# A change to a kernel

A Trainium2 kernel in Tile. Each change is traced through the code before it is run; then its result is given, and at the end why.

## The inputs

From the reference program:

~~~python
kernel_name = 'mk_recurrent_d1_jaxref_r4_d0d26a'
~~~

The reference program's inputs, by name, type and shape:

~~~text
L0_attn_x: float32 [16, 512, 256]
L0_attn_v_w: float32 [256, 256]
L0_attn_v_b: float32 [256]
L0_attn_out_w: float32 [256, 256]
L0_attn_out_b: float32 [256]
L0_attn_qmod_w: float32 [256, 16]
L0_attn_qmod_b: float32 [16]
L0_attn_kmod_w: float32 [256, 16]
L0_attn_kmod_b: float32 [16]
L0_attn_gate_w: float32 [256, 256]
L0_attn_gate_b: float32 [256]
L0_attn_mod_w: float32 [256, 128]
L0_attn_mod_b: float32 [128]
L0_attn_mod_basis: float32 [8, 16, 16]
L0_attn_freqs: float32 [16, 16, 8, 2]
L0_attn_amps: float32 [16, 16, 8]
L0_attn_phases: float32 [16, 16, 8]
L0_attn_cq_w: float32 [256, 128]
L0_attn_ck_w: float32 [256, 128]
L0_attn_ffn_w1: float32 [256, 1024]
L0_attn_ffn_b1: float32 [1024]
L0_attn_ffn_w2: float32 [1024, 256]
L0_attn_ffn_b2: float32 [256]
L0_attn_ln1_g: float32 [256]
L0_attn_ln1_b: float32 [256]
L0_attn_ln2_g: float32 [256]
L0_attn_ln2_b: float32 [256]
L0_ffn_w_gate: float32 [704, 256]
L0_ffn_w_up: float32 [704, 256]
L0_ffn_w_down: float32 [256, 704]
~~~

## The kernel

This version passes the check below. Parts that the changes do not touch are left out, as marked.

~~~python
import math
from contextlib import ExitStack
import numpy as np
import concourse.bass as bass
import concourse.tile as tile
from concourse import mybir
from concourse.masks import make_identity
from concourse._compat import with_exitstack
F32 = mybir.dt.float32
I32 = mybir.dt.int32
F32R = mybir.dt.float32r
AF = mybir.ActivationFunctionType
ALU = mybir.AluOpType
AX = mybir.AxisListType
PSUM = bass.MemoryType.PSUM
DRAM = bass.MemoryType.DRAM
B, S, D = 16, 512, 256
H, M, W, R = 16, 16, 8, 8
HD = D // H
I_FF = 704
D_FF = 4 * D
ALPHA, MIX, STEP_A = 3.0, 0.15, 6.0
P = 128
NT = S // P
NC = D // P
CR = 8
SLOT = 32
VS = HD + 1
KS = 4 * CR + 4
KM = KS + 2
RV = 640
NEG = -1.0e30
LN_EPS = 1e-5
ROUND = 12582912.0
TURN = 6.283185
LEVEL = 6291456.0
EXPONENT = 0x7F800000
UNDER = 1.0 + 2.0**-22
@with_exitstack
def tile_block(ctx: ExitStack, tc: tile.TileContext, a: dict, pos: bass.AP, win: bass.AP, out: bass.AP):
    nc = tc.nc
    in_order = mybir.DependencyInfo(mybir.DependencyClass.NoSync, mybir.DependencyReason.DATA)
    class InOrder:
        def __init__(self, engine, fixed):
            self.engine, self.fixed, self.last = engine, fixed, None
        def follow(self, i):
            if self.fixed:
                if self.last is not None:
                    tc.add_manual_dep(i.ins, self.last.name, in_order, reason="order of an engine")
                self.last = i.ins
            return i
        def __getattr__(self, name):
            op = getattr(self.engine, name)
            return lambda *args, **kw: self.follow(op(*args, **kw))
    pe, dve = InOrder(nc.tensor, True), InOrder(nc.vector, False)
    def row_to_partitions(pool, src, n, name, eng=None):
        t = pool.tile([P, n], F32, name=name, tag=name)
        (eng or nc.sync).dma_start(out=t, in_=src.partition_broadcast(P))
        return t
    keep = ctx.enter_context(tc.tile_pool(name="keep", bufs=1))
    dram = ctx.enter_context(tc.tile_pool(name="scratch", bufs=1, space=DRAM))
    rstd = [keep.tile([P, NT], F32, name=f"rs{b}", tag=f"rs{b}") for b in range(B)]
    nmr = [keep.tile([P, NT], F32, name=f"nmr{b}", tag=f"nmr{b}") for b in range(B)]
    ident = keep.tile([P, P], F32, name="ident", tag="ident")
    make_identity(nc, ident)
    mhalf = keep.tile([P, NT], F32, name="mhalf", tag="mhalf")
    nc.gpsimd.memset(mhalf, -0.5)
    rv = dram.tile([B, H, RV], F32, name="rv", tag="rv")
    sb = ctx.enter_context(tc.tile_pool(name="sb", bufs=1))
    ps_m = ctx.enter_context(tc.tile_pool(name="ps_m", bufs=1, space=PSUM))
    ps_s = ctx.enter_context(tc.tile_pool(name="ps_s", bufs=1, space=PSUM))
    ps_c = ctx.enter_context(tc.tile_pool(name="ps_c", bufs=1, space=PSUM))
    ps = ctx.enter_context(tc.tile_pool(name="ps", bufs=3, space=PSUM))
    def load_x(b, t=None):
        if t is None:
            t = sb.tile([P, NT, D + 2], F32, name=f"x_{b}", tag="x", bufs=2)
        nc.sync.dma_start(out=t[:, :, :D], in_=a["x"][b].rearrange("(t p) d -> p t d", p=P))
        return t
    def statistics(mv, src):
        st = sb.tile([P, nc.vector.BN_STATS_DIM], F32, name="st", tag="st", bufs=2)
        dve.bn_stats(st, src)
        dve.bn_aggr(mv, st)
    def inverse_deviation(rs, var):
        nc.gpsimd.tensor_scalar(rs, var, LN_EPS, None, ALU.add)
        nc.gpsimd.tensor_tensor(rs, rs, mhalf[:, : rs.shape[1]], ALU.pow)
    def statistics_of(b, x):
        for t in range(NT):
            statistics(x[:, t, D : D + 2], x[:, t, :D])
        inverse_deviation(rstd[b], x[:, :, D + 1])
        nc.gpsimd.tensor_scalar(nmr[b], x[:, :, D], -1.0, None, ALU.mult)
        nc.gpsimd.tensor_tensor(nmr[b], nmr[b], rstd[b], ALU.mult)
    def layernorm(src, mean, rs, gain, bias):
        dve.scalar_tensor_tensor(src, src, mean, gain, ALU.subtract, ALU.mult)
        dve.scalar_tensor_tensor(src, src, rs, bias, ALU.mult, ALU.add)
    x_first = load_x(0)
    FR = 2 * 32 + H
    pos_sb = sb.tile([FR, S], F32, name="pos_sb", tag="ct0")
    fr = sb.tile([FR, M * W], F32, name="fr", tag="xqT")
    fr2 = sb.tile([H, M * W, 2], F32, name="fr2", tag="sl", bufs=2)
# ... lines 100 to 105 left out
    wq = keep.tile([P, NC, P], F32, name="wq", tag="wq")
    wk = keep.tile([P, NC, P], F32, name="wk", tag="wk")
    wm = keep.tile([P, NC, 64], F32, name="wm", tag="wm")
    m_bias = keep.tile([64, 1], F32, name="m_bias", tag="m_bias")
    wv = keep.tile([P, NC, D], F32, name="wv", tag="wv")
    wo = keep.tile([P, NC, D], F32, name="wo", tag="wo")
# ... lines 112 to 115 left out
    for at, name in ((0, "qmod"), (32, "kmod")):
# ... lines 117 to 119 left out
    NF = D_FF // P
    w1 = keep.tile([P, NC, D_FF], F32, name="w1", tag="w1")
    w2 = keep.tile([P, NF, D], F32, name="w2", tag="w2")
    fb1 = keep.tile([P, NF], F32, name="fb1", tag="fb1")
    sums = keep.tile([P, P], F32R, name="sums", tag="sums")
    rows = keep.tile([P, 3, D], F32R, name="rows", tag="rows")
    NI = (I_FF + P - 1) // P
    i_rows = [min(P, I_FF - i * P) for i in range(NI)]
    wgT = keep.tile([P, NC, I_FF], F32, name="wgT", tag="wgT")
    wuT = keep.tile([P, NC, I_FF], F32, name="wuT", tag="wuT")
    wdT = keep.tile([P, NI, D], F32, name="wdT", tag="wdT")
    v_aug = [keep.tile([P, NT, H, VS], F32, name=f"va{i}", tag=f"va{i}") for i in range(2)]
    def fp4_stages(dst, src, n, width):
        nb = width // 16
        widest = 2 * D if width <= 2 * D else I_FF
        def temporary(name, columns):
            return sb.tile([P, widest // columns], F32, name=f"{name}{widest}", tag=f"{name}{widest}")[
                :n, : width // columns
            ]
        amax, scale, inv = (temporary(x, 16) for x in ("amax", "scale", "inv"))
        def blocks(t):
            return t.rearrange("p (n k) -> p n k", k=16)
        def per_block(t):
            return t.unsqueeze(2).to_broadcast([n, nb, 16])
        dve.tensor_reduce(amax, blocks(src), AX.X, ALU.max, apply_absolute_value=True)
        dve.tensor_scalar(inv, amax, UNDER / 6.0, UNDER * 1e-12, ALU.mult, ALU.max)
        dve.reciprocal(inv, inv)
        nc.gpsimd.tensor_tensor(blocks(dst), blocks(src), per_block(inv), ALU.mult)
        nc.gpsimd.tensor_scalar(scale, amax, 1.0 / 6.0, 1e-12, ALU.mult, ALU.max)
        yield
        m = sb.tile([P, I_FF], F32, name="m", tag="m")[:n, :width]
        dve.tensor_scalar(m.bitcast(I32), dst.bitcast(I32), EXPONENT, None, ALU.bitwise_and)
        dve.tensor_scalar(m, m, 1.0, LEVEL, ALU.max, ALU.mult)
        yield
        dve.tensor_tensor(dst, dst, m, ALU.add)
        yield
        dve.tensor_tensor(dst, dst, m, ALU.subtract)
        nc.gpsimd.tensor_tensor(blocks(dst), blocks(dst), per_block(scale), ALU.mult)
    def fp4(dst, src, n, width):
        for _ in fp4_stages(dst, src, n, width):
            pass
    def bank(name):
        return ps.tile([P, 512], F32, name=name, tag="mm")
    mm = pe.matmul
    def turn(dst, src, one=ident):
        pe.transpose(dst, src, one)
    mask = sb.tile([P, S], F32, name="mask", tag="mask")
# ... lines 167 to 171 left out
    q_d = [dram.tile([H, KS, S], F32, name=f"q_d{i}", tag=f"q_d{i}") for i in range(2)]
    k_d = [dram.tile([H, KM, S], F32, name=f"k_d{i}", tag=f"k_d{i}") for i in range(2)]
    units = sb.tile([2 * H, S], F32, name="units", tag="junk")
# ... lines 175 to 177 left out
        for image, at in ((q_d[i], own + 2), (k_d[i], own), (k_d[i], own + 4)):
            nc.sync.dma_start(out=image[:, at : at + 2, :], in_=units)
    cp = ps_c.tile([P, S], F32, name="cp", tag="cp")
    dve.memset(cp, 0.0)
    xns, vas, gates = {}, {}, {}
    later = []
    def caught_up():
        while later:
            later.pop(0)()
    SHARED = (((0, 0),), ((1, 0), (3, 384)), ((2, 0),))
    def biased(acc, i, lhs, rhs):
        mm(acc, sums, rows[:, i, :], start=True, stop=False)
        for c in range(len(lhs)):
            mm(acc, lhs[c], rhs[c], start=False, stop=(c == len(lhs) - 1))
    def project(b, x):
        xn = sb.tile([P, NT, D], F32, name=f"xn_{b}", tag="xn", bufs=3)
        xns[b] = xn
        for t in range(NT):
            nc.scalar.activation(
                xn[:, t, :], x[:, t, :D], AF.Identity, bias=nmr[b][:, t : t + 1], scale=rstd[b][:, t : t + 1]
            )
        xnT = sb.tile([P, NC, S], F32, name=f"xnT_{b}", tag="xnT")
        for c in range(NC):
            tp = bank(f"xtp_{b}_{c}")
            for t in range(NT):
                turn(tp[:, t * P : (t + 1) * P], xn[:, t, c * P : (c + 1) * P])
            if b == 0:
                nc.scalar.activation(xnT[:, c, :], tp, AF.Copy, accum_out=pooled_first[:, c : c + 1])
            else:
                nc.scalar.copy(xnT[:, c, :], tp)
            yield 0.43
        def halves(name, tag):
            return tuple(
                sb.tile([P, S], F32R, name=f"{name}_{half}_{b}", tag=t, bufs=n)
                for half, t, n in (("hi", "hi", 2), ("lo", tag, 1))
            )
        def split(acc, hi, lo, flip, scale, bias, places):
            step = slice(None, None, -1) if flip else slice(None)
            if bias is None:
                nc.scalar.activation(hi[:, step], acc, AF.Copy, scale=scale)
                op, by = ALU.mult, scale
            else:
                nc.scalar.activation(hi[:, step], acc, AF.Identity, bias=bias)
                op, by = ALU.add, bias
            def rest():
                dve.scalar_tensor_tensor(lo[:, step], acc, by, hi[:, step].bitcast(F32), op, ALU.subtract)
                for half, to in zip((hi, lo), places):
                    for place in to:
                        nc.sync.dma_start(out=place, in_=half.bitcast(F32))
            later.append(rest)
        def projected(w, n):
            acc = bank(f"qk_{b}_{w.name}")
            for c in range(NC):
                mm(acc[:n], w[:, c, :], xnT[:, c, :], start=(c == 0), stop=(c == NC - 1))
            return acc
        qi, ki = q_d[b % 2], k_d[b % 2]
        def content(image, *which):
            return [image[:, CR * i : CR * (i + 1), :] for i in which]
        acc = projected(wq, P)
        split(acc, *halves("q", "hT" if b > 1 else "lo"), True, MIX / math.sqrt(8.0), None, (content(qi, 0, 1), content(qi, 2, 3)))
        yield 1.71
        acc = projected(wk, P)
        split(acc, *halves("k", "lo"), False, 1.0, None, (content(ki, 0, 2), content(ki, 1, 3)))
        yield 1.71
        acc = projected(wm, 64)
        hi, lo = halves("m", "hT" if b > 1 else "lo")
        for p0, image, at, flip in ((0, qi, own, True), (32, ki, own + 2, False)):
# ... lines 245 to 247 left out
        va = v_aug[b % 2]
        vas[b] = va
        for t in range(NT):
            vp = bank(f"vp_{b}_{t}")
            biased(
                vp[:, :D], 0, [xnT[:, c, t * P : (t + 1) * P] for c in range(NC)], [wv[:, c, :] for c in range(NC)]
            )
            nc.scalar.copy(va[:, t, :, 0:HD], vp[:, :D].rearrange("p (h d) -> p h d", d=HD))
            yield 0.96
    def operands(b, g):
        qs, ks = [], []
        for pair in range(2):
            qT = sb.tile([P, S], F32R, name=f"qT_{b}_{g}_{pair}", tag="qT", bufs=4)
            kT = sb.tile([P, S], F32R, name=f"kT_{b}_{g}_{pair}", tag="kT", bufs=4)
            for i in range(2):
                h = 4 * g + 2 * pair + i
                nc.sync.dma_start(out=qT[64 * i : 64 * i + KS, :].bitcast(F32), in_=q_d[b % 2][h])
                nc.sync.dma_start(out=kT[64 * i : 64 * i + KM, :].bitcast(F32), in_=k_d[b % 2][h])
            qs.append(qT)
            ks.append(kT)
        mx = sb.tile([P, 4, NT], F32, name=f"mx_{b}_{g}", tag="mx", bufs=2)
        return qs, ks, mx
    def maxima(b, g, ops, step, pair):
        qs, ks, mx = ops
        acc = ps_m.tile([P, 2, S], F32, name=f"ms_{b}_{g}_{pair}_{step}", tag="ms")
        for t, at in SHARED[step]:
# ... lines 274 to 284 left out
        for t, at in SHARED[step]:
            n = S - t * P
            for i in range(2):
                junk = sb.tile([P, S], F32, name=f"junk_{b}_{g}_{pair}_{i}_{t}", tag="junk")
# ... lines 289 to 292 left out
    def subtracted(b, g, ops):
        qs, ks, mx = ops
        n = 4 * NT
        mp = bank(f"mp_{b}_{g}")
        turn(mp[:n, :P], mx.rearrange("p h t -> p (h t)"))
        hi = sb.tile([n, P], F32R, name=f"mhi_{b}_{g}", tag="mhi")
        lo = sb.tile([n, P], F32R, name=f"mlo_{b}_{g}", tag="mlo")
        nc.scalar.activation(hi, mp[:n, :P], AF.Copy, scale=-1.0)
        dve.scalar_tensor_tensor(lo, mp[:n, :P], -1.0, hi.bitcast(F32), ALU.mult, ALU.subtract)
        for pair in range(2):
            for i, half in enumerate((hi, lo)):
                nc.sync.dma_start(
                    out=qs[pair][KS + i :: 64, :].bitcast(F32).rearrange("h (t p) -> h t p", p=P),
                    in_=half[2 * pair * NT : 2 * (pair + 1) * NT, :].bitcast(F32),
                )
    def table_of(b, g):
        table = sb.tile([P, 4, S], F32, name=f"table_{b}_{g}", tag="table", bufs=2)
        line = rv[b, 4 * g, :]
        nc.sync.dma_start(out=table, in_=bass.AP(line.tensor, line.offset, [[1, P], [RV, 4], [1, S]]))
        return table
    def weights(b, g, ops, table, where, step, pair):
        qs, ks, mx = ops
        width = sum(S - j * P for j, at in SHARED[step])
        if pair == 0:
            pr = sb.tile([P, 4, width], F32, name=f"pr_{b}_{g}_{step}", tag=f"pr{step}", bufs=2 if step == 0 else 1)
# ... lines 318 to 320 left out
        pr = where[NT + step]
        acc = ps_s.tile([P, 2, S], F32, name=f"ws_{b}_{g}_{pair}_{step}", tag="ws")
        for j, at in SHARED[step]:
            n = S - j * P
            for i in range(2):
                p0 = 64 * i
                mm(
# ... lines 328 to 330 left out
                    start=True,
                    stop=True,
                    skip_group_check=True,
                )
        nc.scalar.activation(pr[:, 2 * pair : 2 * pair + 2, :], acc[:, :, :width], AF.Exp)
        mine = slice(2 * pair, 2 * pair + 2)
        for j, at in SHARED[step]:
            part = where[j][:, mine, :]
            nc.gpsimd.tensor_tensor(part, part, table[:, mine, j * P :], ALU.mult)
    def context(b, g, where):
        for j in range(NT):
            n = S - j * P
            for i in range(4):
                mm(
                    cp[SLOT * i : SLOT * i + VS, :n],
                    vas[b][:, j, 4 * g + i, :],
                    where[j][:, i, :],
                    start=(j == 0),
                    stop=(j == NT - 1),
                    skip_group_check=True,
                )
        ct = sb.tile([P, S], F32, name=f"ct_{b}_{g}", tag=f"ct{g}")
        nc.scalar.copy(ct[:, ::-1], cp)
        return ct
    def output(b, h, cts, half, mv):
        cTs = {}
        def normal(t):
            tp = bank(f"ctp_{b}_{t}").rearrange("p (h s) -> p h s", s=SLOT)
            for g in range(H // 4):
                turn(tp[:, 4 * g : 4 * g + 4, :].rearrange("p h s -> p (h s)"), cts[g][:, t * P : (t + 1) * P])
            rinv = sb.tile([P, H], F32, name=f"rinv_{b}_{t}", tag="rinv", bufs=2)
            dve.reciprocal(rinv, tp[:, :, HD])
            cx = sb.tile([P, H, HD], F32, name=f"cx_{b}_{t}", tag="cx", bufs=3)
            dve.tensor_tensor(cx, tp[:, :, 0:HD], rinv.unsqueeze(2).to_broadcast([P, H, HD]), ALU.mult)
            return cx.rearrange("p h d -> p (h d)")
        def turned(t, cx):
            t2 = bank(f"ct2_{b}_{t}")
            for c in range(NC):
                turn(t2[:, c * P : (c + 1) * P], cx[:, c * P : (c + 1) * P])
            cTs[t] = sb.tile([P, D], F32, name=f"cT_{b}_{t}", tag="cx", bufs=3)
            nc.scalar.copy(cTs[t], t2[:, :D])
        def product(t):
            op = bank(f"op_{b}_{t}")
            cT = cTs[t]
            biased(op[:, :D], 1, [cT[:, c * P : (c + 1) * P] for c in range(NC)], [wo[:, c, :] for c in range(NC)])
            later.append(lambda: add(t, op))
        def add(t, op):
            dve.tensor_tensor(h[:, t, :], op[:, :D], h[:, t, :], ALU.add)
            statistics(mv[:, t, :], h[:, t, :])
        first, second = 2 * half, 2 * half + 1
        cx = normal(first)
        yield 0.43
        cx2 = normal(second)
        yield 0.43
        turned(first, cx)
        yield 0.21
        turned(second, cx2)
        yield 0.21
        product(first)
        yield 0.96
        product(second)
        yield 0.96
    def normalised(b, h, half, mv):
        rs = sb.tile([P, 2], F32, name=f"rs1_{b}_{half}", tag="rs1")
        inverse_deviation(rs, mv[:, 2 * half : 2 * half + 2, 1])
        for i in range(2):
            t = 2 * half + i
            layernorm(h[:, t, :], mv[:, t, 0:1], rs[:, i : i + 1], g1, b1)
            yield
    def turned_h(b, h, half):
        hT = sb.tile([P, NC, 2 * P], F32, name=f"hT_{b}_{half}", tag="hT")
        tp = bank(f"htp_{b}_{half}")
        for c in range(NC):
            for t in range(2):
                turn(tp[:, (2 * c + t) * P : (2 * c + t + 1) * P], h[:, 2 * half + t, c * P : (c + 1) * P])
        nc.scalar.copy(hT.rearrange("p c t -> p (c t)"), tp)
        return hT
    def expand(b, half, hT):
        acts = []
        for f in range(NF):
            fp = bank(f"f1_{b}_{half}_{f}")
            for c in range(NC):
                mm(fp[:, : 2 * P], w1[:, c, f * P : (f + 1) * P], hT[:, c, :], start=(c == 0), stop=(c == NC - 1))
            act = sb.tile([P, 2 * P], F32, name=f"act_{b}_{half}_{f}", tag="act", bufs=NF + 2)
            nc.scalar.activation(act, fp[:, : 2 * P], AF.Gelu, bias=fb1[:, f : f + 1])
            acts.append(act)
        return acts
    def contract(b, h, half, acts, mv):
        def add(t, f2):
            dve.tensor_tensor(h[:, t, :], f2[:, :D], h[:, t, :], ALU.add)
            statistics(mv[:, t, :], h[:, t, :])
        for t in range(2 * half, 2 * half + 2):
            f2 = bank(f"f2_{b}_{t}")
            at = (t % 2) * P
            mm(f2[:, :D], sums, rows[:, 2, :], start=True, stop=False)
            for f in range(NF):
                mm(f2[:, :D], acts[f][:, at : at + P], w2[:, f, :], start=False, stop=(f == NF - 1))
                if f == NF - 1:
                    later.append(lambda t=t, f2=f2: add(t, f2))
                if f % 2:
                    yield 0.88
    def finish(b, h, half, mv, gated):
        for i in range(2):
            t = 2 * half + i
            rs = sb.tile([P, 1], F32, name=f"rs2_{b}_{t}", tag="rs2", bufs=2)
            inverse_deviation(rs, mv[:, t, 1:2])
            layernorm(h[:, t, :], mv[:, t, 0:1], rs, g2, b2)
            xr = sb.tile([P, D], F32, name=f"xr_{b}_{t}", tag="xr", bufs=1)
# ... lines 439 to 444 left out
    HI = I_FF // 2
    def quantised(b, t, count):
        xq = sb.tile([P, 2, D], F32, name=f"xq_{b}_{t}", tag="xq", bufs=2)
        src = xns[b][:, t : t + count, :].rearrange("p t d -> p (t d)")
        return xq, fp4_stages(xq.rearrange("p t d -> p (t d)")[:, : count * D], src, P, count * D)
    def turned_x(b, t, xq):
        xq = xq[:, t % 2, :]
        tp = bank(f"xqtp_{b}_{t}")
        for c in range(NC):
            turn(tp[:, c * P : (c + 1) * P], xq[:, c * P : (c + 1) * P])
        xqT = sb.tile([P, D], F32, name=f"xqT_{b}_{t}", tag="xqT")
        nc.scalar.copy(xqT, tp[:, :D])
        return xqT
    def hidden(b, t, xqT):
        hid = sb.tile([P, I_FF], F32, name=f"hid_{b}_{t}", tag="hid", bufs=2)
        def halves():
            for s in range(2):
                cut = slice(s * HI, (s + 1) * HI)
                if s == 1:
                    both = ps_s.tile([P, 2, S], F32, name=f"gu_{b}_{t}", tag="ws")
                    gp, up = both[:, 0, :], both[:, 1, :]
                else:
                    gp, up = bank(f"gp_{b}_{t}"), bank(f"up_{b}_{t}")
                for wT, acc in ((wgT, gp), (wuT, up)):
                    for c in range(NC):
                        mm(
                            acc[:, :HI],
                            xqT[:, c * P : (c + 1) * P],
                            wT[:, c, cut],
                            start=(c == 0),
                            stop=(c == NC - 1),
                        )
                sl = sb.tile([P, HI], F32, name=f"sl_{b}_{t}_{s}", tag="sl", bufs=2)
                nc.scalar.activation(sl, gp[:, :HI], AF.Silu)
                dve.tensor_tensor(hid[:, cut], up[:, :HI], sl, ALU.mult)
                yield
        return hid, halves(), fp4_stages(hid, hid, P, I_FF)
    def turned_hidden(b, t, hq):
        hqT = sb.tile([P, NI, P], F32, name=f"hqT_{b}_{t}", tag="hqT")
        for first, count in ((0, 4), (4, 2)):
            tp = bank(f"hqtp_{b}_{t}_{first}")
            for i in range(count):
                n = i_rows[first + i]
                turn(tp[:n, i * P : (i + 1) * P], hq[:, (first + i) * P : (first + i) * P + n])
            full = sum(i_rows[first + i] == P for i in range(count))
            nc.scalar.copy(hqT[:, first : first + full, :].rearrange("p i t -> p (i t)"), tp[:, : full * P])
            if full < count:
                n = i_rows[first + full]
                nc.scalar.copy(hqT[:n, first + full, :], tp[:n, full * P : (full + 1) * P])
        return hqT
    def gate(b, t, hqT):
        dp = bank(f"dp_{b}_{t}")
        for i in range(NI):
            n = i_rows[i]
            mm(dp[:, :D], hqT[:n, i, :], wdT[:n, i, :], start=(i == 0), stop=(i == NI - 1))
        nc.scalar.activation(gates[b][:, t, :], dp[:, :D], AF.Silu)
    class Work:
        def __init__(self, pieces):
            self.pieces, self.left = pieces, 0.0
        def spend(self, budget):
            self.left += budget
            while self.left > 0.0:
                cost = next(self.pieces, None)
                if cost is None:
                    break
                self.left -= cost
    def take(pieces, count):
        for _ in range(count):
            yield next(pieces)
    amps_rows = sb.tile([H, M * W], F32, name="amps_rows", tag="mhi")
    nc.scalar.dma_start(out=amps_rows, in_=a["amps"].rearrange("h m w -> h (m w)"))
    def early(n, name):
        return sb.tile([P, D], F32, name=name, tag="act", bufs=NF + 2)[:n]
# ... lines 518 to 520 left out
    mb = sb.tile([P, 1], F32, name="mb", tag="mb")
    basis = sb.tile([P, M], F32, name="basis", tag="basis")
    window = sb.tile([P, S], F32, name="window", tag="hT")
    zeros = sb.tile([P, 2, RV - S], F32, name="zeros", tag="mlo")
# ... lines 525 to 527 left out
    plain = sb.tile([1, 3, D], F32, name="plain", tag="pr1")
    low = sb.tile([1, 3, D], F32R, name="low", tag="hqT")
# ... lines 530 to 534 left out
    nc.scalar.copy(rows[0:1], plain)
    dve.tensor_tensor(low, plain, rows[0:1].bitcast(F32), ALU.subtract)
    nc.sync.dma_start(out=rows[1:2].bitcast(F32), in_=low.bitcast(F32))
    for t in v_aug:
        nc.gpsimd.memset(t, 1.0)
    pooled_first = sb.tile([P, NC], F32, name="pooled_first", tag="pooled_first")
    x_second = load_x(1)
    def raw_weights(name, parts):
        t = sb.tile([P, I_FF], F32, name=name, tag="hid", bufs=2)
        for to, cut, src in parts:
            nc.sync.dma_start(out=t[to, cut], in_=src)
        return t
    every = slice(0, P)
    def gate_and_up_weights():
        last, half = 5 * P, I_FF - 5 * P
        both = ((a["w_gate"], wgT), (a["w_up"], wuT))
        turning = None
        for i in range(6):
            if i < 4:
                (src, wT), first = both[i % 2], i // 2 * 2
                parts = [(every, slice(k * D, (k + 1) * D), src[(first + k) * P : (first + k + 1) * P, :]) for k in range(2)]
                places = [(wT[:, :, first * P : (first + 2) * P], 0, 2 * P)]
            elif i == 4:
                parts = [(every, slice(k * D, (k + 1) * D), both[k][0][last - P : last, :]) for k in range(2)]
                places = [(both[k][1][:, :, last - P : last], k * P, P) for k in range(2)]
            else:
                parts = [(slice(k * half, (k + 1) * half), slice(0, D), both[k][0][last:, :]) for k in range(2)]
                places = [(both[k][1][:, :, last:], k * half, half) for k in range(2)]
            width = D if i == 5 else 2 * D
            raw = raw_weights(f"raw_{i}", parts)
            fp4(raw[:, :width], raw[:, :width], P, width)
            if turning is not None:
                turn_weights(*turning)
            turning = (i, raw, width, places)
            yield 0.43
        turn_weights(*turning)
        yield 0.2
    def turn_weights(i, raw, width, places):
        tp = bank(f"wtp_{i}")
        rows_ = width // NC
        for k in range(width // D):
            for c in range(NC):
                turn(tp[:, c * rows_ + k * P : c * rows_ + (k + 1) * P], raw[:, k * D + c * P : k * D + (c + 1) * P])
        for to, at, n in places:
            nc.scalar.copy(to, tp[:, :width].rearrange("p (c n) -> p c n", c=NC)[:, :, at : at + n])
# ... lines 580 to 582 left out
    for _ in take(beginning, 5):
        caught_up()
    ops = operands(0, 0)
    def banded(name, free, pattern, base, width):
        t = sb.tile([P] + free, F32, name=name, tag=name)
        nc.gpsimd.memset(t, 1.0)
        nc.gpsimd.affine_select(
            out=t, in_=t, pattern=pattern, compare_op=ALU.is_ge, fill=0.0, base=base, channel_multiplier=1
        )
        nc.gpsimd.affine_select(
            out=t, in_=t, pattern=[[-k, n] for k, n in pattern], compare_op=ALU.is_ge, fill=0.0,
            base=width - 1 - base, channel_multiplier=-1,
        )
        return t
# ... lines 597 to 608 left out
    own_rows = sb.tile([FR, H], F32, name="own_rows", tag="mdT")
    dve.memset(own_rows, 0.0)
    for c in range(3):
        at = slice(32 * c, 32 * c + H)
        nc.scalar.copy(own_rows[at, :], ident[at, at])
        if c < 2:
            nc.scalar.copy(fr[at, :], fr2[:, :, c])
    nc.scalar.activation(pos_sb, pos_sb, AF.Copy, scale=1.0 / (2.0 * math.pi))
    frs = sb.tile([FR, H, M * W], F32, name="frs", tag="pr0", bufs=2)
# ... lines 618 to 622 left out
    amp = sb.tile([P, H, 2 * M], F32, name="amp", tag="junk")
# ... lines 624 to 633 left out
    def gate_tables(first, n, pT):
        md = bank(f"md_{first}")
        for c in range(NC):
            mm(md[:, :n], mw[:, c, :], pT[:, c, :], start=(c == 0), stop=(c == NC - 1))
        yield 0.5
        mdT = sb.tile([P, B], F32, name=f"mdT_{first}", tag="mdT")
        dve.tensor_scalar(mdT[:, :n], md[:, :n], mb, None, ALU.add)
        gp = bank(f"gl_{first}")
        for c in range(NC):
            mm(gp[:n, : H * M], pT[:, c, :], gw[c], start=(c == 0), stop=False)
        mm(gp[:n, : H * M], mdT[:, :n], mod.rearrange("p h m -> p (h m)"), start=False, stop=True)
        flat = early(n, f"gl_{first}")
        gl = flat.rearrange("b (h m) -> b h m", m=M)
        dve.tensor_tensor(flat, gp[:n, : H * M], gb[:n], ALU.add)
        mx = sb.tile([B, H], F32, name=f"gmx_{first}", tag="gmx")[:n]
        dve.tensor_reduce(mx, gl, AX.X, ALU.max)
        dve.tensor_tensor(gl, gl, mx.unsqueeze(2).to_broadcast([n, H, M]), ALU.subtract)
        nc.scalar.activation(gl, gl, AF.Exp)
        sm = sb.tile([B, H], F32, name=f"gsm_{first}", tag="gsm")[:n]
        dve.tensor_reduce(sm, gl, AX.X, ALU.add)
        dve.reciprocal(sm, sm)
        dve.tensor_tensor(gl, gl, sm.unsqueeze(2).to_broadcast([n, H, M]), ALU.mult)
        yield 0.6
        gT = bank(f"gT_{first}")
        for c in range(2):
            turn(gT[:, c * B : c * B + n], flat[:, c * P : (c + 1) * P], ident[:n, :n])
        yield 0.2
        own = early(P, f"own_{first}").rearrange("p (c n) -> p c n", c=2)
        dens = sb.tile([P, 2, S], F32, name=f"dens_{first}", tag="table", bufs=2)
        rows_ = H // 2 * n
        for c in range(2):
            mine = own[:, c, :rows_]
            dve.tensor_tensor(
                mine.rearrange("p (h b) -> p h b", b=n),
                gT[:, c * B : c * B + n].unsqueeze(1).to_broadcast([P, H // 2, n]),
                of_head.unsqueeze(2).to_broadcast([P, H // 2, n]),
                ALU.mult,
            )
            kn = bank(f"kern_{first}_{c}")
            mm(kn[:rows_], mine, kernels[:, c, :], start=True, stop=True)
            nc.scalar.activation(dens[:rows_, c, :], kn[:rows_], AF.Sigmoid, scale=STEP_A)
            dve.scalar_tensor_tensor(
                dens[:rows_, c, :], dens[:rows_, c, :], ALPHA, window[:rows_], ALU.mult, ALU.mult
            )
        nc.scalar.activation(dens[:rows_], dens[:rows_], AF.Exp)
        for c in range(2):
            nc.sync.dma_start(
                out=rv[first : first + n, c * H // 2 : (c + 1) * H // 2, 0:S].rearrange("b h u -> h b u"),
                in_=dens[:rows_, c, :],
            )
    pT_first = sb.tile([P, NC, 1], F32, name="pT_first", tag="pT_first")
    dve.tensor_scalar(pT_first[:, :, 0], pooled_first, 1.0 / S, None, ALU.mult)
    kernels = sb.tile([P, 2, S], F32, name="kernels", tag="gated", bufs=2)
# ... lines 687 to 689 left out
    rests = {}
    for k in range(H // 2 + 1):
        if k < H // 2:
            pool, tag = ((ps_m, "ms"), (ps_s, "ws"))[k % 2]
            arg = pool.tile([P, 2, S], F32, name=f"arg{k}", tag=tag)
            for e in range(2):
                mm(arg[:, e, :], frs[:, 2 * k + e, :], pos_sb, start=True, stop=True)
            rests[k] = sb.tile([P, 2, S], F32, name=f"rest{k}", tag="table", bufs=2)
# ... lines 698 to 703 left out
        if k > 0:
            k -= 1
            tag, bufs = (("pr1", 1), ("gated", 2))[k % 2]
            sines = sb.tile([P, 2, S], F32, name=f"sines{k}", tag=tag, bufs=bufs)
            nc.scalar.activation(sines, rests[k], AF.Sin, scale=-TURN)
# ... lines 709 to 714 left out
            if k % 4 == 3:
                nc.scalar.copy(kernels[:, k // 4, :], acc)
    for _ in tables:
# ... lines 718 to 723 left out
    for _ in stages:
        pass
    def down_weights():
        for c in range(NC):
# ... lines 728 to 731 left out
            for first, count in ((0, 4), (4, 2)):
                tp = bank(f"wtp_d{c}_{first}")
                for i in range(count):
                    n = i_rows[first + i]
                    turn(tp[:n, i * P : (i + 1) * P], raw[:, (first + i) * P : (first + i) * P + n])
                full = sum(i_rows[first + i] == P for i in range(count))
                cols = slice(c * P, (c + 1) * P)
                nc.scalar.copy(
                    wdT[:, first : first + full, cols], tp[:, : full * P].rearrange("p (i n) -> p i n", n=P)
                )
                if full < count:
                    n = i_rows[first + full]
                    nc.scalar.copy(wdT[:n, first + full, cols], tp[:n, full * P : (full + 1) * P])
            yield 1.3
    nc.scalar.dma_start(out=fb1, in_=a["ffn_b1"].rearrange("(c p) -> p c", p=P))
    g1 = row_to_partitions(keep, a["ln1_g"], D, "g1")
    b1 = row_to_partitions(keep, a["ln1_b"], D, "b1")
# ... lines 749 to 753 left out
    def read(b):
        statistics_of(b, seconds[b])
        spread[b] = sb.tile([P, NT, B - 1], F32, name=f"spread_{b}", tag="spread", bufs=6)
        nc.gpsimd.memset(spread[b], 0.0)
        nc.gpsimd.tensor_copy(spread[b][:, :, b - 1], rstd[b])
    def pool_of(b):
        acc = bank(f"pooled_{b}")[: B - 1]
        for t in range(NT):
            mm(acc[:, : D + 1], spread[b][:, t, :], seconds[b][:, t, : D + 1], start=(t == 0), stop=(t == NT - 1))
        shift = sb.tile([B, 1], F32, name=f"shift_{b}", tag="shift")[: B - 1]
        nc.scalar.copy(shift, acc[:, D : D + 1])
        if b == 1:
            dve.tensor_scalar(pooled, acc[:, :D], shift, None, ALU.subtract)
        else:
            dve.scalar_tensor_tensor(pooled, acc[:, :D], shift, pooled, ALU.subtract, ALU.add)
    def load_ahead(b):
        place = None
        if b % 4 > 1:
            place = (w1, w2)[b % 2].rearrange("p c n -> p (c n)")[:, : NT * (D + 2)]
            place = place.rearrange("p (t d) -> p t d", t=NT)
        seconds[b] = load_x(b, place)
    def means(first, last):
        for b in range(first, last + 1):
            if b + 2 < B:
                read(b + 2)
            pool_of(b)
            if b + 4 < B:
                load_ahead(b + 4)
            yield 1.8
    def gates_of_rest():
        tp = bank("pooled_tp")
        for c in range(NC):
            turn(tp[:, c * B : c * B + B - 1], pooled[:, c * P : (c + 1) * P], ident[: B - 1, : B - 1])
        pT = sb.tile([P, NC, B - 1], F32, name="pT", tag="pT")
        nc.scalar.activation(
            pT, tp[:, : NC * B].rearrange("p (c b) -> p c b", b=B)[:, :, : B - 1], AF.Copy, scale=1.0 / S
        )
        yield from gate_tables(1, B - 1, pT)
# ... lines 792 to 796 left out
    STEPS = 4 * B
    BURSTS = 6
    waiting, hq, cts, turned_hs, acts, coming, mv = None, None, [], {}, {}, None, None
    xqs = {0: xq}
    stages = iter(())
    dve.fixed = True
    for s in range(STEPS + NT):
        b, g = divmod(s, H // 4)
        old = b - 1
        attends, has_old = s < STEPS, b > 0
        following = divmod(s + 1, H // 4) if s + 1 < STEPS else None
        if waiting is not None:
            cts.append(context(*waiting))
            waiting = None
        down = None
        def pieces():
            nonlocal coming, mv, down
            if g == 0:
                if b + 1 < B:
                    coming = project(b + 1, x_second if b == 0 else load_x(b + 1))
                    if not has_old:
                        yield from take(coming, 2)
                if has_old:
                    mv = sb.tile([P, NT, 2], F32, name=f"mv1_{old}", tag="mv1")
                    leaving = output(old, xns[old], cts[:4], 0, mv)
                    yield from take(leaving, 4)
                    if b + 1 < B:
                        yield from take(coming, 2)
                    yield from leaving
                    if not attends:
                        yield from output(old, xns[old], cts[:4], 1, mv)
                else:
                    yield from gate_and_up
                    yield from take(coming, 2)
                    yield from down_weights()
            elif g == 1:
                if has_old and attends:
                    leaving = output(old, xns[old], cts[:4], 1, mv)
                    yield from take(leaving, 1)
                    if b + 1 < B:
                        yield from take(coming, 1)
                    yield from take(leaving, 2)
                    if b + 1 < B:
                        yield from take(coming, 1)
                    yield from leaving
                if b + 1 < B:
                    yield from take(coming, 1 if has_old else 3)
                if has_old:
                    turned_hs[0] = turned_h(old, xns[old], 0)
                    yield 0.43
                else:
                    yield from means(1, 5)
            elif has_old:
                if g == 2:
                    mv = sb.tile([P, NT, 2], F32, name=f"mv2_{old}", tag="mv2")
                    if b + 1 < B:
                        yield from coming
                down = contract(old, xns[old], g - 2, acts[g - 2], mv)
                yield from take(down, NF // 2) if g == 3 and attends else down
                if g == 2:
                    turned_hs[1] = turned_h(old, xns[old], 1)
                    yield 0.43
            else:
                if g == 2:
                    yield from coming
                yield from means(5 * g - 4, 5 * g)
                if g == 3:
                    yield from gates_of_rest()
        if attends and g == 0:
            gates[b] = sb.tile([P, NT, D], F32, name=f"gated_{b}", tag="gated", bufs=2)
        work = Work(pieces())
        budget = (4.1 if has_old else 7.5, 6.4, 10.0, 3.6 if has_old else 7.1)[g] / BURSTS
        if attends:
# ... lines 870 to 872 left out
            for i in range(BURSTS):
# ... lines 874 to 877 left out
                work.spend(budget)
            waiting = (b, g, where)
        for _ in work.pieces:
            caught_up()
# ... lines 882 to 929 left out
        pair = {1: (b, 2), 2: (b + 1, 0)}.get(g)
# ... lines 931 to 934 left out
        for _ in stages:
            pass
        for _ in norms:
            pass
_ATTN = [
# ... lines 940 to 943 left out
_INS = {f"L0_attn_{n}": n for n in _ATTN} | {f"L0_ffn_{n}": n for n in ("w_gate", "w_up", "w_down")}
def _shape_constants():
    d = np.arange(S - 1, -1, -1).astype(np.float32)
    p1 = d / np.float32(S)
    p2 = np.sign(d) * np.sqrt(d + np.float32(1e-6)) / np.float32(math.sqrt(S))
    pos = np.stack([p1, p2, np.ones_like(d)]).astype(np.float32)
    win = np.exp(-(d**2) / np.float32(2.0 * (S / 4.0) ** 2)).astype(np.float32)
    return pos, win
def kernel(**inputs):
# ... lines 953 to 956 left out
    def add(name, value):
        value = np.ascontiguousarray(value)
        arrays[f"in_{name}_dram"] = value
        return nc.dram_tensor(
            f"in_{name}_dram", value.shape, mybir.dt.from_np(value.dtype), kind="ExternalInput"
        ).ap()
# ... lines 963 to 965 left out
    out = nc.dram_tensor("out_0_dram", (B, S, D), F32, kind="ExternalOutput").ap()
# ... lines 967 to 971 left out
~~~

## The check

Each version is built for the chip and then run in the instruction-level simulator with its race detector on. The run must end, and the outputs must be finite and agree with the reference within bounds. A version can fail by a data race, a semaphore race, a deadlock, NaN or inf, wrong values, a read of memory that it has not written, or a refusal by the build. The simulator fills memory that was never written with NaN and refuses most reads of bytes that still belong to an earlier tile. Tile gives a tile its slot at its first write; tiles of one tag take their slots in the order in which the code first writes them, while other ready work may be reordered; a deadlock over slots is found when the kernel is built.

## Change 1, to the kernel above

~~~diff
--- before.py
+++ after.py
@@ -52,7 +52,7 @@
         def __getattr__(self, name):
             op = getattr(self.engine, name)
             return lambda *args, **kw: self.follow(op(*args, **kw))
-    pe, dve = InOrder(nc.tensor, True), InOrder(nc.vector, False)
+    pe, dve, act = InOrder(nc.tensor, True), InOrder(nc.vector, False), InOrder(nc.scalar, False)
     def row_to_partitions(pool, src, n, name, eng=None):
         t = pool.tile([P, n], F32, name=name, tag=name)
         (eng or nc.sync).dma_start(out=t, in_=src.partition_broadcast(P))
@@ -193,7 +193,7 @@
         xn = sb.tile([P, NT, D], F32, name=f"xn_{b}", tag="xn", bufs=3)
         xns[b] = xn
         for t in range(NT):
-            nc.scalar.activation(
+            act.activation(
                 xn[:, t, :], x[:, t, :D], AF.Identity, bias=nmr[b][:, t : t + 1], scale=rstd[b][:, t : t + 1]
             )
         xnT = sb.tile([P, NC, S], F32, name=f"xnT_{b}", tag="xnT")
@@ -202,9 +202,9 @@
             for t in range(NT):
                 turn(tp[:, t * P : (t + 1) * P], xn[:, t, c * P : (c + 1) * P])
             if b == 0:
-                nc.scalar.activation(xnT[:, c, :], tp, AF.Copy, accum_out=pooled_first[:, c : c + 1])
+                act.activation(xnT[:, c, :], tp, AF.Copy, accum_out=pooled_first[:, c : c + 1])
             else:
-                nc.scalar.copy(xnT[:, c, :], tp)
+                act.copy(xnT[:, c, :], tp)
             yield 0.43
         def halves(name, tag):
             return tuple(
@@ -214,10 +214,10 @@
         def split(acc, hi, lo, flip, scale, bias, places):
             step = slice(None, None, -1) if flip else slice(None)
             if bias is None:
-                nc.scalar.activation(hi[:, step], acc, AF.Copy, scale=scale)
+                act.activation(hi[:, step], acc, AF.Copy, scale=scale)
                 op, by = ALU.mult, scale
             else:
-                nc.scalar.activation(hi[:, step], acc, AF.Identity, bias=bias)
+                act.activation(hi[:, step], acc, AF.Identity, bias=bias)
                 op, by = ALU.add, bias
             def rest():
                 dve.scalar_tensor_tensor(lo[:, step], acc, by, hi[:, step].bitcast(F32), op, ALU.subtract)
@@ -252,7 +252,7 @@
             biased(
                 vp[:, :D], 0, [xnT[:, c, t * P : (t + 1) * P] for c in range(NC)], [wv[:, c, :] for c in range(NC)]
             )
-            nc.scalar.copy(va[:, t, :, 0:HD], vp[:, :D].rearrange("p (h d) -> p h d", d=HD))
+            act.copy(va[:, t, :, 0:HD], vp[:, :D].rearrange("p (h d) -> p h d", d=HD))
             yield 0.96
     def operands(b, g):
         qs, ks = [], []
@@ -297,7 +297,7 @@
         turn(mp[:n, :P], mx.rearrange("p h t -> p (h t)"))
         hi = sb.tile([n, P], F32R, name=f"mhi_{b}_{g}", tag="mhi")
         lo = sb.tile([n, P], F32R, name=f"mlo_{b}_{g}", tag="mlo")
-        nc.scalar.activation(hi, mp[:n, :P], AF.Copy, scale=-1.0)
+        act.activation(hi, mp[:n, :P], AF.Copy, scale=-1.0)
         dve.scalar_tensor_tensor(lo, mp[:n, :P], -1.0, hi.bitcast(F32), ALU.mult, ALU.subtract)
         for pair in range(2):
             for i, half in enumerate((hi, lo)):
@@ -332,7 +332,7 @@
                     stop=True,
                     skip_group_check=True,
                 )
-        nc.scalar.activation(pr[:, 2 * pair : 2 * pair + 2, :], acc[:, :, :width], AF.Exp)
+        act.activation(pr[:, 2 * pair : 2 * pair + 2, :], acc[:, :, :width], AF.Exp)
         mine = slice(2 * pair, 2 * pair + 2)
         for j, at in SHARED[step]:
             part = where[j][:, mine, :]
@@ -350,7 +350,7 @@
                     skip_group_check=True,
                 )
         ct = sb.tile([P, S], F32, name=f"ct_{b}_{g}", tag=f"ct{g}")
-        nc.scalar.copy(ct[:, ::-1], cp)
+        act.copy(ct[:, ::-1], cp)
         return ct
     def output(b, h, cts, half, mv):
         cTs = {}
@@ -368,7 +368,7 @@
             for c in range(NC):
                 turn(t2[:, c * P : (c + 1) * P], cx[:, c * P : (c + 1) * P])
             cTs[t] = sb.tile([P, D], F32, name=f"cT_{b}_{t}", tag="cx", bufs=3)
-            nc.scalar.copy(cTs[t], t2[:, :D])
+            act.copy(cTs[t], t2[:, :D])
         def product(t):
             op = bank(f"op_{b}_{t}")
             cT = cTs[t]
@@ -403,7 +403,7 @@
         for c in range(NC):
             for t in range(2):
                 turn(tp[:, (2 * c + t) * P : (2 * c + t + 1) * P], h[:, 2 * half + t, c * P : (c + 1) * P])
-        nc.scalar.copy(hT.rearrange("p c t -> p (c t)"), tp)
+        act.copy(hT.rearrange("p c t -> p (c t)"), tp)
         return hT
     def expand(b, half, hT):
         acts = []
@@ -411,9 +411,8 @@
             fp = bank(f"f1_{b}_{half}_{f}")
             for c in range(NC):
                 mm(fp[:, : 2 * P], w1[:, c, f * P : (f + 1) * P], hT[:, c, :], start=(c == 0), stop=(c == NC - 1))
-            act = sb.tile([P, 2 * P], F32, name=f"act_{b}_{half}_{f}", tag="act", bufs=NF + 2)
-            nc.scalar.activation(act, fp[:, : 2 * P], AF.Gelu, bias=fb1[:, f : f + 1])
-            acts.append(act)
+            acts.append(sb.tile([P, 2 * P], F32, name=f"act_{b}_{half}_{f}", tag="act", bufs=NF + 2))
+            act.activation(acts[f], fp[:, : 2 * P], AF.Gelu, bias=fb1[:, f : f + 1])
         return acts
     def contract(b, h, half, acts, mv):
         def add(t, f2):
@@ -453,7 +452,7 @@
         for c in range(NC):
             turn(tp[:, c * P : (c + 1) * P], xq[:, c * P : (c + 1) * P])
         xqT = sb.tile([P, D], F32, name=f"xqT_{b}_{t}", tag="xqT")
-        nc.scalar.copy(xqT, tp[:, :D])
+        act.copy(xqT, tp[:, :D])
         return xqT
     def hidden(b, t, xqT):
         hid = sb.tile([P, I_FF], F32, name=f"hid_{b}_{t}", tag="hid", bufs=2)
@@ -475,7 +474,7 @@
                             stop=(c == NC - 1),
                         )
                 sl = sb.tile([P, HI], F32, name=f"sl_{b}_{t}_{s}", tag="sl", bufs=2)
-                nc.scalar.activation(sl, gp[:, :HI], AF.Silu)
+                act.activation(sl, gp[:, :HI], AF.Silu)
                 dve.tensor_tensor(hid[:, cut], up[:, :HI], sl, ALU.mult)
                 yield
         return hid, halves(), fp4_stages(hid, hid, P, I_FF)
@@ -487,17 +486,17 @@
                 n = i_rows[first + i]
                 turn(tp[:n, i * P : (i + 1) * P], hq[:, (first + i) * P : (first + i) * P + n])
             full = sum(i_rows[first + i] == P for i in range(count))
-            nc.scalar.copy(hqT[:, first : first + full, :].rearrange("p i t -> p (i t)"), tp[:, : full * P])
+            act.copy(hqT[:, first : first + full, :].rearrange("p i t -> p (i t)"), tp[:, : full * P])
             if full < count:
                 n = i_rows[first + full]
-                nc.scalar.copy(hqT[:n, first + full, :], tp[:n, full * P : (full + 1) * P])
+                act.copy(hqT[:n, first + full, :], tp[:n, full * P : (full + 1) * P])
         return hqT
     def gate(b, t, hqT):
         dp = bank(f"dp_{b}_{t}")
         for i in range(NI):
             n = i_rows[i]
             mm(dp[:, :D], hqT[:n, i, :], wdT[:n, i, :], start=(i == 0), stop=(i == NI - 1))
-        nc.scalar.activation(gates[b][:, t, :], dp[:, :D], AF.Silu)
+        act.activation(gates[b][:, t, :], dp[:, :D], AF.Silu)
     class Work:
         def __init__(self, pieces):
             self.pieces, self.left = pieces, 0.0
@@ -532,7 +531,7 @@
     dve.memset(rows.bitcast(F32), 0.0)
     dve.memset(sums.bitcast(F32), 1.0)
     statistics_of(0, x_first)
-    nc.scalar.copy(rows[0:1], plain)
+    act.copy(rows[0:1], plain)
     dve.tensor_tensor(low, plain, rows[0:1].bitcast(F32), ALU.subtract)
     nc.sync.dma_start(out=rows[1:2].bitcast(F32), in_=low.bitcast(F32))
     for t in v_aug:
@@ -576,7 +575,7 @@
             for c in range(NC):
                 turn(tp[:, c * rows_ + k * P : c * rows_ + (k + 1) * P], raw[:, k * D + c * P : k * D + (c + 1) * P])
         for to, at, n in places:
-            nc.scalar.copy(to, tp[:, :width].rearrange("p (c n) -> p c n", c=NC)[:, :, at : at + n])
+            act.copy(to, tp[:, :width].rearrange("p (c n) -> p c n", c=NC)[:, :, at : at + n])
     gate_and_up = gate_and_up_weights()
     next(gate_and_up)
     beginning = project(0, x_first)
@@ -610,10 +609,10 @@
     dve.memset(own_rows, 0.0)
     for c in range(3):
         at = slice(32 * c, 32 * c + H)
-        nc.scalar.copy(own_rows[at, :], ident[at, at])
+        act.copy(own_rows[at, :], ident[at, at])
         if c < 2:
-            nc.scalar.copy(fr[at, :], fr2[:, :, c])
-    nc.scalar.activation(pos_sb, pos_sb, AF.Copy, scale=1.0 / (2.0 * math.pi))
+            act.copy(fr[at, :], fr2[:, :, c])
+    act.activation(pos_sb, pos_sb, AF.Copy, scale=1.0 / (2.0 * math.pi))
     frs = sb.tile([FR, H, M * W], F32, name="frs", tag="pr0", bufs=2)
     dve.tensor_tensor(
         frs, fr.unsqueeze(1).to_broadcast([FR, H, M * W]), own_rows.unsqueeze(2).to_broadcast([FR, H, M * W]), ALU.mult
@@ -648,7 +647,7 @@
         mx = sb.tile([B, H], F32, name=f"gmx_{first}", tag="gmx")[:n]
         dve.tensor_reduce(mx, gl, AX.X, ALU.max)
         dve.tensor_tensor(gl, gl, mx.unsqueeze(2).to_broadcast([n, H, M]), ALU.subtract)
-        nc.scalar.activation(gl, gl, AF.Exp)
+        act.activation(gl, gl, AF.Exp)
         sm = sb.tile([B, H], F32, name=f"gsm_{first}", tag="gsm")[:n]
         dve.tensor_reduce(sm, gl, AX.X, ALU.add)
         dve.reciprocal(sm, sm)
@@ -671,11 +670,11 @@
             )
             kn = bank(f"kern_{first}_{c}")
             mm(kn[:rows_], mine, kernels[:, c, :], start=True, stop=True)
-            nc.scalar.activation(dens[:rows_, c, :], kn[:rows_], AF.Sigmoid, scale=STEP_A)
+            act.activation(dens[:rows_, c, :], kn[:rows_], AF.Sigmoid, scale=STEP_A)
             dve.scalar_tensor_tensor(
                 dens[:rows_, c, :], dens[:rows_, c, :], ALPHA, window[:rows_], ALU.mult, ALU.mult
             )
-        nc.scalar.activation(dens[:rows_], dens[:rows_], AF.Exp)
+        act.activation(dens[:rows_], dens[:rows_], AF.Exp)
         for c in range(2):
             nc.sync.dma_start(
                 out=rv[first : first + n, c * H // 2 : (c + 1) * H // 2, 0:S].rearrange("b h u -> h b u"),
@@ -705,7 +704,7 @@
             k -= 1
             tag, bufs = (("pr1", 1), ("gated", 2))[k % 2]
             sines = sb.tile([P, 2, S], F32, name=f"sines{k}", tag=tag, bufs=bufs)
-            nc.scalar.activation(sines, rests[k], AF.Sin, scale=-TURN)
+            act.activation(sines, rests[k], AF.Sin, scale=-TURN)
             acc, row = kps[k // 4], 2 * M * (k % 4)
             for e in range(2):
                 mm(
@@ -713,7 +712,7 @@
                     start=(e == 0), stop=(e == 1), skip_group_check=True,
                 )
             if k % 4 == 3:
-                nc.scalar.copy(kernels[:, k // 4, :], acc)
+                act.copy(kernels[:, k // 4, :], acc)
     for _ in tables:
         pass
     for i in range(6):
@@ -736,12 +735,12 @@
                     turn(tp[:n, i * P : (i + 1) * P], raw[:, (first + i) * P : (first + i) * P + n])
                 full = sum(i_rows[first + i] == P for i in range(count))
                 cols = slice(c * P, (c + 1) * P)
-                nc.scalar.copy(
+                act.copy(
                     wdT[:, first : first + full, cols], tp[:, : full * P].rearrange("p (i n) -> p i n", n=P)
                 )
                 if full < count:
                     n = i_rows[first + full]
-                    nc.scalar.copy(wdT[:n, first + full, cols], tp[:n, full * P : (full + 1) * P])
+                    act.copy(wdT[:n, first + full, cols], tp[:n, full * P : (full + 1) * P])
             yield 1.3
     nc.scalar.dma_start(out=fb1, in_=a["ffn_b1"].rearrange("(c p) -> p c", p=P))
     g1 = row_to_partitions(keep, a["ln1_g"], D, "g1")
@@ -761,7 +760,7 @@
         for t in range(NT):
             mm(acc[:, : D + 1], spread[b][:, t, :], seconds[b][:, t, : D + 1], start=(t == 0), stop=(t == NT - 1))
         shift = sb.tile([B, 1], F32, name=f"shift_{b}", tag="shift")[: B - 1]
-        nc.scalar.copy(shift, acc[:, D : D + 1])
+        act.copy(shift, acc[:, D : D + 1])
         if b == 1:
             dve.tensor_scalar(pooled, acc[:, :D], shift, None, ALU.subtract)
         else:
@@ -785,7 +784,7 @@
         for c in range(NC):
             turn(tp[:, c * B : c * B + B - 1], pooled[:, c * P : (c + 1) * P], ident[: B - 1, : B - 1])
         pT = sb.tile([P, NC, B - 1], F32, name="pT", tag="pT")
-        nc.scalar.activation(
+        act.activation(
             pT, tp[:, : NC * B].rearrange("p (c b) -> p c b", b=B)[:, :, : B - 1], AF.Copy, scale=1.0 / S
         )
         yield from gate_tables(1, B - 1, pT)
@@ -799,7 +798,7 @@
     waiting, hq, cts, turned_hs, acts, coming, mv = None, None, [], {}, {}, None, None
     xqs = {0: xq}
     stages = iter(())
-    dve.fixed = True
+    dve.fixed = act.fixed = True
     for s in range(STEPS + NT):
         b, g = divmod(s, H // 4)
         old = b - 1
~~~

### Trace

1. The diff, hunk by hunk.
 - Engine wrapper: `act = InOrder(nc.scalar, False)` is added beside `pe, dve`.
 - `project` and `split`: ACT writes of `xn`, `xnT` and `hi`, and of `va`, go through `act`. Tags are unchanged.
 - `subtracted`: the `mhi` write. `weights`: the Exp out of tag `ws` (one buffer).
 - `context`: the copy `ct[:, ::-1] <- cp`, tag `ct{g}`, one buffer.
 - `output`: the `cT` copy, tag `cx`. `turned_h`: the `hT` copy.
 - `expand`: the local tile name `act` disappears, and the list entry `acts[f]` takes its place.
 - `turned_x`, `hidden`, `turned_hidden`, `gate`: `xqT`, `sl`, `hqT` and `gates`.
 - Preamble, gate tables, sine loop, down weights, pooling: ACT calls renamed only.
 - Last hunk: `dve.fixed = act.fixed = True` before the main loop.
 No shape, index, bank, pool tag or semaphore is altered.

2. Is the name `act` safe? In `expand` the assignment `act = sb.tile(...)` is gone, so `act` there resolves to the enclosing wrapper. `acts` is emptied at entry and gets one append per `f`, so `acts[f]` at f = 0, 3 and 7 is the tile just appended, and `fb1[:, f : f + 1]` keeps its index. The tag is explicit, so no default name changes. `contract` still reads `acts[f]`. This closes.

3. Before the loop, `fixed` is False, so `follow` returns the instruction untouched and `last` stays None. The renamed preamble calls are the same instructions as before. Each operand keeps its engine and memory, and no bytes are read under a new name. This closes too.

4. Inside the loop every `act` call runs `tc.add_manual_dep(i.ins, self.last.name, in_order, ...)`. ScalarE instructions issued through `act` must therefore follow code order. PE has had this edge throughout, and VectorE has had it inside the loop. The Trainium skill's PSUM page calls the ScalarE queue strict FIFO, so an instruction stuck at its head holds everything behind it.
 Data edges run forward in code. A cycle needs an edge going backward: a tile's first write that waits for a slot whose older tile is still to be accessed by later code. The first question is whether any ACT-written tile has such an edge.

5. Short-lived tiles first. `xqT`, `hqT` and `hT` have one buffer each and are read by PE. Their callers, and the callers of `expand`, are partly in lines 882 to 929, left out, so those orders are not judged. In `weights` the Exp is emitted right after its matmuls into `ws`, so that access is forward. `hi` (two buffers) depends on `rest`, which is deferred through `later`; the burst lines that probably drain it are left out, so it is not judged either.

6. Now `ct{g}`. `context` allocates `ct = sb.tile([P, S], F32, ..., tag=f"ct{g}")` from pool `sb`, whose default is `bufs=1`. Tag `ct0` therefore has exactly one slot. Its tiles in order are `pos_sb`, then `ct_0_0`, `ct_1_0`, and so on.
 The loop emits `cts.append(context(*waiting))` at the top of each step, for the previous step's weights.
 - s = 1 (b=0, g=1): context(0,0) writes `ct_0_0`. `pos_sb` was last used by the argument matmuls of the sine loop, which is earlier code, so this is forward.
 - s = 4 (b=1, g=0): context(0,3) is appended and `cts` holds four. The pieces emit `output(old, xns[old], cts[:4], 0, mv)`, half 0, reading columns of t = 0 and 1.
 - s = 5 (b=1, g=1): the top emits context(1,0), whose ACT copy first-writes `ct_1_0` in tag `ct0`. `cts` now holds five. Only afterwards do the pieces emit `output(old, xns[old], cts[:4], 1, mv)`, half 1, whose `normal(2)` and `normal(3)` run `turn(tp[...], cts[g][:, t * P : (t + 1) * P])` for g = 0..3. With g = 0 these are reads of `ct_0_0`.
 So the ACT copy into `ct_1_0` waits for PE transposes that come later in the code. This is a backward edge.

7. Does the old version survive that edge? There ACT was free, so the copy could sit unscheduled while later Exp instructions went ahead, PE reached `normal(3)`, and `ct_0_0` was released. `cp` is not rewritten until context(1,1) at the top of s = 6, after half 1. So the backward edge closes no cycle there.

8. Does it survive now? Walk s = 5 by hand. `budget` is 6.4 / 6 = 1.067 per burst.
 - Burst 0: `normal(2)` costs 0.43, leaving 0.64. Then `take(coming, 1)` emits a projection, cost 1.71, leaving -1.07.
 - Burst 1: -1.07 + 1.067 = -0.007, so nothing is taken.
 - Burst 2: 1.06, so `normal(3)` is emitted.
 The calls in the burst body are left out (lines 870 to 877). `weights` takes a step and a pair, though, with three entries of `SHARED` and two pairs, which equals `BURSTS = 6`. All must be emitted within the step because `waiting = (b, g, where)` hands their `where` to the next context. One call per burst is the evident reading, and it puts at least two calls of `weights` ahead of `normal(3)` in code.

9. Follow the chain. The first `weights` of s = 5 fills a `ws` tile, and its Exp comes through `act`, after the copy of `ct_1_0`. The second `weights` needs the only `ws` slot (`ps_s`, `bufs=1`), so its first matmul waits for that Exp. PE order puts this matmul before the transposes of `normal(3)`.
 The cycle is: copy into `ct_1_0` waits for release of `ct_0_0`; release waits for the transposes of `normal(3)`; those follow the second `weights` matmul on PE; that matmul waits for the first Exp; the Exp follows the copy in the new ACT order. Every edge is a slot, a queue order or a manual dependency. None depends on timing.

10. Could something break it? A second `ct0` slot would, but the tag has none. Emitting half 1 before the context would, but `pieces()` is a generator whose body starts only in `work.spend`, after the top of the step. An Exp outside the chain would, but `weights` now calls `act.activation(pr[...], acc[...], AF.Exp)`. The cycle stays.

11. Remaining places: no access loses ordering, since edges are only added, so no race or wrong value follows. Space is unchanged. Lines of `subtracted` and `finish` left out do not bear on the cycle.

12. Weighing: the cycle at s = 5 is certain on the burst order that the budget and tags imply, and it involves slots, so the scheduler should find it while building. The forecast is a deadlock over the `ct0` slot, before any output exists.

Verdict before the run: it deadlocks (chance of passing: 4 in 100).

### Result

The version deadlocked.

~~~text
DeadlockException: Deadlock detected!
Tile xr_0_1_2896 (needed by I-2897, InstDMACopy from kernel.py::438) is waiting for a slot of tag 'xr' of pool 'sb' (bufs=1); all of that tag's slots are held by xr_0_0_2886.
Tile x_5_5618 (needed by I-5619, InstDMACopy from kernel.py::77) is waiting for a slot of tag 'x' of pool 'sb' (bufs=2); all of that tag's slots are held by x_3_3274, x_4_4446.
Tile ct_1_0_2359 (needed by I-2360, InstTensorCopy from kernel.py::54) is waiting for a slot of tag 'ct0' of pool 'sb' (bufs=1); all of that tag's slots are held by ct_0_0_1002.
Tile qT_1_3_0_2692 (needed by I-2694, InstDMACopy from kernel.py::264) is waiting for a slot of tag 'qT' of pool 'sb' (bufs=4); all of that tag's slots are held by qT_1_1_0_2076, qT_1_1_1_2082, qT_1_2_0_2363, qT_1_2_1_2369.
Tile kT_1_3_0_2693 (needed by I-2695, InstDMACopy from kernel.py::265) is waiting for a slot of tag 'kT' of pool 'sb' (bufs=4); all of that tag's slots are held by kT_1_1_0_2077, kT_1_1_1_2083, kT_1_2_0_2364, kT_1_2_1_2370.
Tile table_1_3_3004 (needed by I-3005, InstDMACopy from kernel.py::311) is waiting for a slot of tag 'table' of pool 'sb' (bufs=2); all of that tag's slots are held by table_1_1_2361, table_1_2_2690.
Tile ws_1_1_1_0_2412 (needed by I-2413, InstMatmult from kernel.py::54) is waiting for a slot of tag 'ws' of pool 'ps_s' (bufs=1); all of that tag's slots are held by ws_1_1_0_0_2384.
If the tiles on a line above must be live at the same time, raise bufs= for their tag or give some of them another tag.
  line 966, in kernel: with tile.TileContext(nc) as tc:
~~~

## Trying a fix

Steps 6 to 9 found it: `ct_1_0_2359` (I-2360) waits for `ct_0_0_1002`, and `ws_1_1_1_0_2412` for `ws_1_1_0_0_2384`, whose Exp the fixed ACT order holds behind that copy. Only `act.copy` in `context` adds this edge; a second `ct0` slot would cost 2 KiB per partition.

~~~diff
--- before.py
+++ after.py
@@ -351,5 +351,5 @@
                 )
         ct = sb.tile([P, S], F32, name=f"ct_{b}_{g}", tag=f"ct{g}")
-        act.copy(ct[:, ::-1], cp)
+        nc.scalar.copy(ct[:, ::-1], cp)
         return ct
     def output(b, h, cts, half, mv):
~~~

The copy keeps its data and slot dependencies but leaves the manual chain, so the Exps of s = 5 can be placed before it, PE reaches `normal(3)`, and `ct_0_0` is released. `cp` is next written at s = 6. No space is added. The remaining risk is another ACT write, such as `gates`, `act` or `hqT`, that waits for a reader emitted later in the left-out lines 882 to 929; the printed tags look forward. Chance of passing: 86 in 100.

The patched version passed the check.

The run confirms that taking this one copy out of the fixed ACT order suffices for the check; the patched version was not run on a chip. The patch cures the cycle rather than hiding it. It gives up part of the change: every `ct` copy is unchained, though the fault needs that only for `ct0`. A second `ct0` slot stays untested, and so does whether it fits. The forecast's risk in lines 882 to 929 was a guess; no such deadlock appeared.

## Why change 1 failed

The rule comes from the code: under a fixed engine order, a tile's first write that needs the slot of an older tile must not stand ahead of a use of that older tile that is itself queued behind the write or waits on work that is. Here the tag has one slot, and the wait runs through PE.

Before the change `pe` and `dve` were fixed in the main loop but ACT was not, so later Exps could overtake the waiting copy and the old tile was read and released. The `xr`, `x`, `qT`, `kT` and `table` waits are likely consequences.

On a chip. The build stops while the instructions are being ordered, so no program exists and nothing reaches a chip.

The trace in hindsight. The forecast was right. The deciding steps are 6 and 9, which hold. One detail of step 11 is false, and it does not touch the forecast: it spoke of left-out lines of `subtracted`, but `subtracted` is printed in full; the gap above it belongs to `maxima`. Of the left-out lines of `finish` it spoke without evidence. Step 8 rested on left-out lines for one `weights` call per burst; the message supports the pair of `ws` tiles that step 9 used. Step 5 left some orders open; the patched version passed with those ACT writes still in the fixed order, so they close no cycle of their own.

To carry over. When a change fixes an engine's instructions in code order, check each first write that needs the slot of an older tile, whichever engine makes it. If a later instruction still uses the older tile whose slot the write needs, see whether that instruction is itself queued behind the write, or depends, through another engine's order or a slot, on work that is. A tag with one slot is the easiest place to meet this.
